# Output stage rebuilt around three-token runs: the residual is parked in DRAM, reloaded in a 128-partition layout, mixed into eight PSUM banks and stored in longer rows

A Trainium2 kernel in raw Bass, reviewed for correctness before it was run.

## The reference

~~~python
import numpy as np
import jax
import jax.numpy as jnp
def _softmax(x, axis=-1):
    return jax.nn.softmax(x, axis=axis)
def _gelu(x):
    return jax.nn.gelu(x, approximate=True)
def _silu(x):
    return jax.nn.silu(x)
def _sigmoid(x):
    return jax.nn.sigmoid(x)
def _layernorm(x, axis=-1, eps=1e-05):
    m = jnp.mean(x, axis=axis, keepdims=True)
    v = jnp.var(x, axis=axis, keepdims=True)
    return (x - m) / jnp.sqrt(v + eps)
def _scatter_add(tgt, idx, src, axis=0):
    return tgt.at[idx].add(src)
def _segment_sum(src, seg, n):
    return jax.ops.segment_sum(src, seg, n)
kernel_name = 'mk_audio_tower_d1_tok_audfeat512_r4_6cce78'
def setup_inputs(seed: int=0):
    np.random.seed(seed)
    _w = jnp.asarray
    def _rec_inputs():
        import jax
        import jax.numpy as jnp
        _rk = jax.random.key(seed)
        x = -7.10856e-05 + 0.999911 * jax.random.normal(jax.random.fold_in(_rk, 1), (64, 750, 128), jnp.float32)
        return x
    x = _rec_inputs()
    def _L0_tok_setup():
        import jax, jax.numpy as jnp
        import numpy as np
        import math
        B, T, D = (32, 1024, 128)
        P, S = (16, 8)
        E = 128
        def _compute_patch_pad(T, P, S):
            if T <= 0:
                return 0
            if T < P:
                return P - T
            n_patches = math.ceil((T - P) / S) + 1
            return max(0, (n_patches - 1) * S + P - T)
        key = jax.random.key(seed)
        k1, k2, k3 = jax.random.split(key, 3)
        x = jax.random.normal(k1, (B, T, D), dtype=jnp.float32)
        bound = 1.0 / math.sqrt(P * D)
        W = jax.random.uniform(k2, (E, P * D), dtype=jnp.float32, minval=-bound, maxval=bound)
        b = jax.random.uniform(k3, (E,), dtype=jnp.float32, minval=-bound, maxval=bound)
        return {'x': x, 'W': W, 'b': b}
    _L0_tok_all = _L0_tok_setup()
    _L0_tok_in = {k: v for k, v in _L0_tok_all.items() if k in ('W', 'b')}
    del _L0_tok_all
    def _L0_attn_setup():
        import jax, jax.numpy as jnp
        import numpy as np
        import math
        DIM = 128
        HEADS = 8
        DIM_HEAD = 64
        INNER = HEADS * DIM_HEAD
        B = 2
        N = 512
        def _alibi_slopes(heads):
            def pow2(n):
                start = 2 ** (-2 ** (-(math.log2(n) - 3)))
                return [start * start ** i for i in range(n)]
            if math.log2(heads).is_integer():
                return pow2(heads)
            cp2 = 2 ** math.floor(math.log2(heads))
            return pow2(cp2) + pow2(2 * cp2)[0::2][:heads - cp2]
        def _proj(xp, w1, wd):
            y = jnp.einsum('ed,bdn->ben', w1, xp)
            y = wd[None, :, 0:1] * y[..., :-2] + wd[None, :, 1:2] * y[..., 1:-1] + wd[None, :, 2:3] * y[..., 2:]
            return y
        def _split_heads(y, b, n):
            return y.reshape(b, HEADS, DIM_HEAD, n).transpose(0, 1, 3, 2)
        key = jax.random.key(seed)
        ks = jax.random.split(key, 9)
        s = 0.02
        return {'x': jax.random.normal(ks[0], (B, N, DIM), dtype=jnp.float32), 'gamma': jnp.ones((DIM,), jnp.float32), 'beta': jnp.zeros((DIM,), jnp.float32), 'wq1': jax.random.normal(ks[1], (INNER, DIM), jnp.float32) * s, 'wqd': jax.random.normal(ks[2], (INNER, 3), jnp.float32) * s, 'wk1': jax.random.normal(ks[3], (INNER, DIM), jnp.float32) * s, 'wkd': jax.random.normal(ks[4], (INNER, 3), jnp.float32) * s, 'wv1': jax.random.normal(ks[5], (INNER, DIM), jnp.float32) * s, 'wvd': jax.random.normal(ks[6], (INNER, 3), jnp.float32) * s, 'wout': jax.random.normal(ks[7], (DIM, INNER), jnp.float32) * s}
    _L0_attn_all = _L0_attn_setup()
    _L0_attn_in = {k: v for k, v in _L0_attn_all.items() if k in ('gamma', 'beta', 'wq1', 'wqd', 'wk1', 'wkd', 'wv1', 'wvd', 'wout')}
    del _L0_attn_all
    def _L0_ffn_setup():
        import jax, jax.numpy as jnp
        import numpy as np
        TOP_K = 2
        key = jax.random.key(seed)
        k1, k2, k3, k4 = jax.random.split(key, 4)
        B, S, D, F, E = (4, 128, 128, 512, 16)
        hidden_states = jax.random.normal(k1, (B, S, D), dtype=jnp.float32)
        gate_weight = jax.random.normal(k2, (E, D), dtype=jnp.float32) * 0.02
        w1 = jax.random.normal(k3, (E, F, D), dtype=jnp.float32) * 0.02
        w2 = jax.random.normal(k4, (E, D, F), dtype=jnp.float32) * 0.02
        return {'hidden_states': hidden_states, 'gate_weight': gate_weight, 'w1': w1, 'w2': w2}
    _L0_ffn_all = _L0_ffn_setup()
    _L0_ffn_in = {k: v for k, v in _L0_ffn_all.items() if k in ('gate_weight', 'w1', 'w2')}
    del _L0_ffn_all
    return {'x': x, 'L0_tok_W': _L0_tok_in['W'], 'L0_tok_b': _L0_tok_in['b'], 'L0_attn_gamma': _L0_attn_in['gamma'], 'L0_attn_beta': _L0_attn_in['beta'], 'L0_attn_wq1': _L0_attn_in['wq1'], 'L0_attn_wqd': _L0_attn_in['wqd'], 'L0_attn_wk1': _L0_attn_in['wk1'], 'L0_attn_wkd': _L0_attn_in['wkd'], 'L0_attn_wv1': _L0_attn_in['wv1'], 'L0_attn_wvd': _L0_attn_in['wvd'], 'L0_attn_wout': _L0_attn_in['wout'], 'L0_ffn_gate_weight': _L0_ffn_in['gate_weight'], 'L0_ffn_w1': _L0_ffn_in['w1'], 'L0_ffn_w2': _L0_ffn_in['w2']}
def reference(x, L0_tok_W, L0_tok_b, L0_attn_gamma, L0_attn_beta, L0_attn_wq1, L0_attn_wqd, L0_attn_wk1, L0_attn_wkd, L0_attn_wv1, L0_attn_wvd, L0_attn_wout, L0_ffn_gate_weight, L0_ffn_w1, L0_ffn_w2):
    import jax
    import jax.numpy as jnp
    def _L0_tok_ref(x, W, b):
        import jax, jax.numpy as jnp
        import numpy as np
        import math
        B, T, D = (32, 1024, 128)
        P, S = (16, 8)
        E = 128
        def _compute_patch_pad(T, P, S):
            if T <= 0:
                return 0
            if T < P:
                return P - T
            n_patches = math.ceil((T - P) / S) + 1
            return max(0, (n_patches - 1) * S + P - T)
        Bx, Tx, Dx = x.shape
        pad = _compute_patch_pad(Tx, P, S)
        if pad > 0:
            x = jnp.pad(x, ((0, 0), (0, pad), (0, 0)))
        T_pad = x.shape[1]
        Np = (T_pad - P) // S + 1
        idx = jnp.arange(Np)[:, None] * S + jnp.arange(P)[None, :]
        patches = x[:, idx, :]
        Wr = W.reshape(E, Dx, P)
        tokens = jnp.einsum('bnpd,edp->bne', patches, Wr) + b
        return tokens
    def _L0_attn_ref(x, gamma, beta, wq1, wqd, wk1, wkd, wv1, wvd, wout):
        import jax, jax.numpy as jnp
        import numpy as np
        import math
        DIM = 128
        HEADS = 8
        DIM_HEAD = 64
        INNER = HEADS * DIM_HEAD
        B = 2
        N = 512
        def _alibi_slopes(heads):
            def pow2(n):
                start = 2 ** (-2 ** (-(math.log2(n) - 3)))
                return [start * start ** i for i in range(n)]
            if math.log2(heads).is_integer():
                return pow2(heads)
            cp2 = 2 ** math.floor(math.log2(heads))
            return pow2(cp2) + pow2(2 * cp2)[0::2][:heads - cp2]
        def _proj(xp, w1, wd):
            y = jnp.einsum('ed,bdn->ben', w1, xp)
            y = wd[None, :, 0:1] * y[..., :-2] + wd[None, :, 1:2] * y[..., 1:-1] + wd[None, :, 2:3] * y[..., 2:]
            return y
        def _split_heads(y, b, n):
            return y.reshape(b, HEADS, DIM_HEAD, n).transpose(0, 1, 3, 2)
        b, n, d = x.shape
        scale = DIM_HEAD ** (-0.5)
        mu = jnp.mean(x, axis=-1, keepdims=True)
        var = jnp.var(x, axis=-1, keepdims=True)
        xn = (x - mu) / jnp.sqrt(var + 1e-05) * gamma + beta
        xp = jnp.pad(xn.transpose(0, 2, 1), ((0, 0), (0, 0), (2, 0)))
        q = _split_heads(_proj(xp, wq1, wqd), b, n) * scale
        k = _split_heads(_proj(xp, wk1, wkd), b, n)
        v = _split_heads(_proj(xp, wv1, wvd), b, n)
        sim = jnp.einsum('bhid,bhjd->bhij', q, k)
        slopes = jnp.asarray(_alibi_slopes(HEADS), dtype=sim.dtype)
        idx = jnp.arange(n)
        bias = -jnp.abs(idx[None, :] - idx[:, None]).astype(sim.dtype)
        sim = sim + bias[None, None] * slopes[None, :, None, None]
        causal = jnp.triu(jnp.ones((n, n), bool), 1)
        sim = jnp.where(causal[None, None], -jnp.finfo(sim.dtype).max, sim)
        attn = jax.nn.softmax(sim, axis=-1)
        out = jnp.einsum('bhij,bhjd->bhid', attn, v)
        out = out.transpose(0, 2, 1, 3).reshape(b, n, INNER)
        return out @ wout.T
    def _L0_ffn_ref(hidden_states, gate_weight, w1, w2):
        import jax, jax.numpy as jnp
        import numpy as np
        TOP_K = 2
        B, S, D = hidden_states.shape
        E = gate_weight.shape[0]
        x = hidden_states.reshape(-1, D)
        gate_logits = x @ gate_weight.T
        top_vals, top_idx = jax.lax.top_k(gate_logits, TOP_K)
        routing_w = jax.nn.softmax(top_vals, axis=-1)
        mask = jnp.any(top_idx[:, :, None] == jnp.arange(E)[None, None, :], axis=1)
        h = jax.nn.silu(jnp.einsum('td,efd->tef', x, w1))
        counts = jnp.sum(mask, axis=0)
        h_sum = jnp.einsum('tef,te->ef', h, mask.astype(h.dtype))
        h_mean = h_sum / jnp.maximum(counts, 1)[:, None].astype(h.dtype)
        y_mean = jnp.einsum('ef,edf->ed', h_mean, w2)
        y_mean = jnp.where((counts > 0)[:, None], y_mean, 0.0)
        out = jnp.einsum('tk,tkd->td', routing_w, y_mean[top_idx])
        return out.reshape(B, S, D)
    h = _L0_tok_ref(x, L0_tok_W, L0_tok_b)
    h = h + _L0_attn_ref(_layernorm(h, axis=-1), L0_attn_gamma, L0_attn_beta, L0_attn_wq1, L0_attn_wqd, L0_attn_wk1, L0_attn_wkd, L0_attn_wv1, L0_attn_wvd, L0_attn_wout)
    h = h + _L0_ffn_ref(_layernorm(h, axis=-1), L0_ffn_gate_weight, L0_ffn_w1, L0_ffn_w2)
    return h
_drawn_inputs = setup_inputs
def setup_inputs(seed=0):
    import zlib
    import numpy as np
    out = dict(_drawn_inputs(seed))
    spreads = {'L0_attn_gamma': (1.0, 0.6), 'L0_attn_beta': (0.0, 0.8)}
    factors = {'L0_attn_wq1': 8.0,
     'L0_attn_wqd': 8.0,
     'L0_attn_wk1': 8.0,
     'L0_attn_wkd': 8.0,
     'L0_attn_wv1': 8.0,
     'L0_attn_wvd': 8.0,
     'L0_attn_wout': 8.0,
     'L0_ffn_gate_weight': 4.966,
     'L0_ffn_w1': 6.077,
     'L0_ffn_w2': 4.783}
    for name, (base, spread) in spreads.items():
        noise = np.random.default_rng([zlib.crc32(name.encode()), seed]).standard_normal(out[name].shape)
        drawn = base * np.exp(spread * noise) if base else spread * noise
        out[name] = jnp.asarray(drawn.astype(out[name].dtype))
    for name, factor in factors.items():
        out[name] = (out[name] * factor).astype(out[name].dtype)
    return out
~~~

## The kernel before

This version passed the check below.

Parts that the change does not touch are left out, as marked.

~~~python
from contextlib import ExitStack
import concourse.bass as bass
from concourse import mybir
F32 = mybir.dt.float32
F32R = mybir.dt.float32r
BF16 = mybir.dt.bfloat16
I32 = mybir.dt.int32
U32 = mybir.dt.uint32
ALU = mybir.AluOpType
ACT = mybir.ActivationFunctionType
AXX = mybir.AxisListType.X
B, T, D = 64, 750, 128
P, S = 16, 8
NT = 93
MR = NT + 1
H, DH = 8, 64
E, F = 16, 512
EPS = 1e-5
GB = 4
NG = B // GB
GM = GB * MR
PIECE = 2 * GM
NPIECE = NG * GB
GT = GB * NT
QB = H * DH // 128
NBLK = 3 * QB
CAP = B * NT + 128
ROWS = E * CAP + 128
NTILE = (2 * B * NT + E * 127) // 128
FB = F // 128
ROUND, QUAD = 12, 4
FULL_AFTER = 11
EARLY = 36
NRE = 24
W1P = E * F // (2 * GB)
ESTRIDE = 32
FIRST = 8
EINV = 0.36787944117144233
C_IOTA, C_BASE, C_TILE, C_BLK, C_REP, C_END = 0, E, 2 * E, 2 * E + 1, 2 * E + 1 + GB, 2 * E + 1 + GB + 128
def build(nc, x, w_tok, b_tok, gamma, beta, wq, wk, wv, cq, ck, cv, w_out, w_gate, w1, w2,
          c_ident, c_bias, c_tri, c_misc, out):
    rows = nc.dram_tensor("expert_rows", [ROWS, D], F32, kind="Internal").ap()
    ctx = ExitStack()
    with ctx:
        def sb(name, shape, dt=F32):
            return ctx.enter_context(nc.sbuf_tensor(name, shape, dt))
        def sem(name):
            return ctx.enter_context(nc.semaphore(name))
        with ExitStack() as phase0:
            first_raw = {q: phase0.enter_context(nc.sbuf_tensor(f"x_first_raw{q}", [D, PIECE], F32)) for q in range(2, FIRST)}
            first_pair = {q: [phase0.enter_context(nc.sbuf_tensor(f"x_first_{part}{q}", [D, PIECE + 2], F32R))
                              for part in ("hi", "lo")] for q in range(2, FIRST)}
        w1s = sb("w1s", [D, E * F])
        mean = sb("mean", [128, FB, E * ESTRIDE])
        rwT = sb("rwT", [128, NG * NT])
        vrow = [sb(f"vrow{u}", [NT, H, DH]) for u in range(2)]
        hn = [sb(f"hn{u}", [NT, GB, D]) for u in range(2)]
        hnT = sb("hnT", [D, GT])
        hot = sb("hot", [NT, 2 * GB, E])
        sel = sb("sel", [NT, 2 * GB, E])
        wsel = sb("wsel", [NT, 2 * GB, E])
        btok = sb("btok", [D, 1])
        gam = sb("gam", [D, 1])
        bet = sb("bet", [D, 1])
# ... lines 65 to 68 left out
        bias = sb("bias", [NT, 2, GT], BF16)
        ident16 = sb("ident16", [128, 128], BF16)
        tri = sb("tri", [NT, NT], BF16)
        ones16 = sb("ones16", [NT, 128], BF16)
        misc = sb("misc", [128, C_END])
        half = sb("half", [NT, GB])
        einv = sb("einv", [NT, GB])
        zeros = sb("zeros", [128, D])
        tokT = sb("tokT", [D, GT])
        resid = sb("resid", [NT, B * D])
        stat = sb("stat", [NT, GB, 6])
        mv = sb("mv", [NT, GB, 2])
        veps = sb("veps", [NT, GB])
        rstd = sb("rstd", [NT, GB])
        nmean = sb("nmean", [NT, GB])
        shift = sb("shift", [NT, GB])
        xn = sb("xn", [NT, GB, D])
        xnT = sb("xnT", [D, GT])
        qkv = [sb(f"qkv{u}", [128, NBLK, GB, NT]) for u in range(2)]
# ... lines 88 to 109 left out
        slot = [sb(f"slot{u}", [NT, 2 * GB], I32) for u in range(2)]
        rw = sb("rw", [NT, GB, ESTRIDE])
        cnt = sb("cnt", [128, E])
        cnti = sb("cnti", [128, E], I32)
        cntt = sb("cntt", [128, E], I32)
        tcol = sb("tcol", [128, 8])
        taili = sb("taili", [1, E], I32)
        cnt_e, fl_e, tend_e, past_e, used_e, ones_e = (sb(f"{name}_e", [128, E]) for name in
                                                       ("cnt", "fl", "tend", "past", "used", "ones"))
        cnti_e, cntt_e = (sb(f"{name}_e", [128, E], I32) for name in ("cnti", "cntt"))
        tcol_e = sb("tcol_e", [128, 8])
        tab_e = sb("tab_e", [1, 2 * 128], I32)
        NR, NX, NO = 6, 4, 2
        DOWN_COLS = 128 // ESTRIDE
        OUT_ROWS = ((0, 80), (80, NT))
        AHEAD = 3
        late = [qkv[u][:].rearrange("p k b n -> p (k b n)") for u in range(2)]
        act = [late[0][:, k * F:(k + 1) * F] for k in range(NX)]
        wtile = [late[0][:, (NX + k) * F:(NX + k + 1) * F] for k in range(NX)]
        part = sb("part", [128, NTILE, FB])
        act_e = act + [late[1][:, k * F:(k + 1) * F] for k in range(3)] + [late[1][:, 2336:2336 + F]]
        NA = len(act_e)
        partT = late[1][:, 512:1024]
        ymix = late[1][:, 2 * GB * D:2 * GB * D + D]
        spare = late[1][:, 3 * GB * D:]
        ysb = spare[:, 1924:1924 + D]
        with ExitStack() as phase1:
            def split_sb(name, shape):
                return tuple(phase1.enter_context(nc.sbuf_tensor(f"{name}_{part}", shape, F32R)) for part in ("hi", "lo"))
            x_hi, x_lo = zip(*(split_sb(f"x{u}", [D, PIECE + 2]) for u in range(2)))
            x_raw = [phase1.enter_context(nc.sbuf_tensor(f"x_raw{u}", [D, PIECE], F32)) for u in range(2)]
            wtok_hi, wtok_lo = split_sb("wtok", [D, GB, 4, D])
            wqkv_hi, wqkv_lo = split_sb("wqkv", [D, NBLK, 128])
            xnT_hi, xnT_lo = zip(*(split_sb(f"xnT{u}", [D, GT]) for u in range(2)))
        xs = [sb(f"xs{k}", [128, D]) for k in range(NR)]
        xsE = [sb(f"xsE{k}", [128, D]) for k in range(NRE)]
        xsQ = [sb(f"xsQ{u}", [D, QUAD * 128]) for u in range(2)]
        xsT = [xsQ[0][:, k * 128:(k + 1) * 128] for k in range(NX)]
        w2s = [sb(f"w2_{j}", [128, E, D]) for j in range(FB)]
        owner = spare[:, 280:280 + E]
        tab = spare[0:1, 500:500 + 2 * 128].bitcast(I32)
        ntl, mine, tend, past, pastt, invc = (spare[:, 400 + k * E:400 + (k + 1) * E] for k in range(6))
        psTP = ctx.enter_context(nc.psum_tensor("psTP", [128, 4, 512], F32))
        psSO = ctx.enter_context(nc.psum_tensor("psSO", [128, 4, 512], F32))
        psTok, psP, psV = psTP[:, 0, :], [psTP[:, 1, :], psTP[:, 2, :]], psTP[:, 3, :]
        psS, psO = psSO[:, 0:2, :], psSO[:, 2:4, :]
        psMix = [psTP, psSO]
        psWout = psO[:NT, 0, 384:512]
        psLate = psP[1][:NT, 384:512]
        psTot = psO[:, 1, 0:E]
        psRT = psV[:, 384:384 + NT]
        psPT = [psO[:NT, 0, 0:GT], psV[:NT, 0:GT]]
        psHn = psO[:, 1, 0:GT]
        psGate = psO[:NT, 1, 384:448]
        psRank = psO[:NT, 1, 448:512]
        idxf = psO[:NT, 1, 384:392].rearrange("p (k b) -> p k b", k=2)
        wden = psO[:NT, 1, 392:396]
        wts = psO[:NT, 1, 396:404].rearrange("p (k b) -> p k b", k=2)
        slotf = psO[:NT, 1, 404:412]
        def sums(t):
            if not isinstance(t, int) or t <= NG:
                return psS[:NT, :, 4 * NT:4 * NT + 4], psS[:NT, :, 4 * NT + 4:4 * NT + 8]
            bank = psTok if t == NG + 1 else psP[0]
            return tuple(bank[:NT, at:at + 8].rearrange("p (a h) -> p a h", a=2) for at in (496, 504))
        psOut = [psX4[:NT, :, :] for psX4 in psMix]
        psX = [psS[:, 0, :], psS[:, 1, :], psV, psTok]
        psUp = [psO[:, 0, :], psO[:, 1, :], psP[0], psP[1]]
        x_in = [sem(f"x_in{u}") for u in range(2)]
        x_first = {k: sem(f"x_first{k}") for k in range(1, FIRST // 2)}
        small_in, attn_w_in, proj_w_in, expert_w_in, zero_tile_out = (
            sem("small_in"), sem("attn_w_in"), sem("proj_w_in"), sem("expert_w_in"), sem("zero_tile_out"))
        tok_w_in = [sem(f"tok_w_in{s}") for s in range(GB)]
        late_w_in = sem("late_w_in")
        wtok_hi_done, wtok_lo_done, wqkv_hi_done, wqkv_lo_done, pads_ready = (
            sem("wtok_hi_done"), sem("wtok_lo_done"), sem("wqkv_hi_done"), sem("wqkv_lo_done"), sem("pads_ready"))
        half_ready = sem("half_ready")
        consts_ready, zeros_ready, taps_ready, bias_cast, rwzero_ready = (
            sem("consts_ready"), sem("zeros_ready"), sem("taps_ready"), sem("bias_cast"), sem("rwzero_ready"))
        x_hi_done, x_lo_done = sem("x_hi_done"), sem("x_lo_done")
        tap_mm, tok_evac, tok_tr, res_evac = sem("tap_mm"), sem("tok_evac"), sem("tok_tr"), sem("res_evac")
# ... lines 190 to 216 left out
        early_step, early_tcol, early_mm, early_table = (
            sem("early_step"), sem("early_tcol"), sem("early_mm"), sem("early_table"))
        xs_in = [sem(f"xs_in{k}") for k in range(NR)]
        xs_early = [sem(f"xs_early{k}") for k in range(NRE)]
        xs_tr, xs_evac, up_mm, silu_done, sum_mm = (
            sem("xs_tr"), sem("xs_evac"), sem("up_mm"), sem("silu_done"), sem("sum_mm"))
        w_dve_ready, w_act_ready, tile_sum, part_tr, part_evac, mean_ready, down_mm, y_evac, y_rep, ymix_ready = (
            sem("w_dve_ready"), sem("w_act_ready"), sem("tile_sum"), sem("part_tr"), sem("part_evac"), sem("mean_ready"),
            sem("down_mm"), sem("y_evac"), sem("y_rep"), sem("ymix_ready"))
        mean_zero, mix_mm, out_add = sem("mean_zero"), sem("mix_mm"), sem("out_add")
        out_done = [sem(f"out_done{p}") for p in range(2)]
        ACT_PIECES = {(0, 0): (2, 3), (0, 1): (4,), (0, 2): (5,), (0, 3): (6,), (1, 0): (7,), (1, 1): (), (1, 2): ()}
        POOL_PIECES = {**ACT_PIECES, (0, 0): (1, 2), (0, 1): (3, 4)}
        iota = misc[:NT, C_IOTA:C_IOTA + E]
        def heads(psum, width):
            return psum[:NT, :, 0:4 * width].rearrange("p a (h c) -> p a h c", c=width)
        def wait(eng, s, value):
            if isinstance(value, int) and value <= 0:
                return
            eng.wait_ge(s, value)
        passed = sem("passed")
        def raw(q):
            if isinstance(q, int) and 2 <= q < FIRST:
                return first_raw[q][:, :]
            return None
        def x_pair(q, u):
            if isinstance(q, int) and q in first_pair:
                return first_pair[q]
            return x_hi[u], x_lo[u]
        def wait_x(eng, t, s):
            q = t * GB + s
# ... lines 248 to 267 left out
        WARM = 22
        FULL = Stage([True] * 6)
        LOOP_FROM, LOOP_PAIRS = 6, (NG - 8) // 2
        LAST_T = NG + 4
# ... lines 272 to 279 left out
        def fetch_tiles(eng, first):
# ... lines 281 to 285 left out
            def fetch(i, k):
                start = eng.value_load(tab[0:1, bass.ds(i, 1)], min_val=0, max_val=E * CAP)
                wait(eng, xs_tr, i - (NR - 1))
                eng.dma_start(xs[k][:, :], rows[bass.ds(start, 128), :]).then_inc(xs_in[k], 16)
            for k in range(first, NR, 2):
                fetch(EARLY + k, k)
            with eng.Fori(EARLY // NR + 1, NTILE // NR) as r:
                for k in range(first, NR, 2):
                    fetch(r * NR + k, k)
        def fetch_early(eng, first, count):
            if first == 0:
                eng.wait_ge(early_table, 1)
                for u in range(2):
                    eng.wait_ge(scattered[u], 16 * 2 * GB * ((FULL_AFTER + 1 - u) // 2))
            for i in range(first, first + count):
                start = eng.value_load(tab_e[0:1, i:i + 1], min_val=0, max_val=E * CAP)
                wait(eng, xs_tr, i - (NRE - 1))
                eng.dma_start(xsE[i % NRE][:, :], rows[bass.ds(start, 128), :]).then_inc(xs_early[i % NRE], 16)
        BY_ACT = (1, 3, 6, 8, 11)
        def copies(k):
            return k % ROUND in BY_ACT
        def run_tiles(eng, body):
            for k in range(ROUND):
                body(EARLY // ROUND, k)
            with eng.Fori(EARLY // ROUND + 1, NTILE // ROUND - 1) as r:
                for k in range(ROUND):
                    body(r, k)
            for k in range(ROUND):
                body(NTILE // ROUND - 1, k)
        def exists(i):
            return not isinstance(i, int) or i < NTILE
        def expert(eng, copy, i, k, done):
            table = tab_e if isinstance(i, int) and i < EARLY else tab
            at = eng.value_load(table[0:1, bass.ds(i + 128, 1)], min_val=0, max_val=(E - 1) * F)
            wait_apart(eng, up_mm, i - (NX - 1))
            copy(wtile[k % NX][:, :], w1s[:, bass.ds(at, F)]).then_inc(done, 1)
        def at(t, s, *slots):
            return isinstance(t, int) and (t - NG, s) in slots
        def late_slot(t, s):
            return at(t, s, (2, 0), (2, 1), (2, 2), (2, 3), (3, 0))
        LAST_QUADS = range(4, EARLY // QUAD)
        TABLE_QUAD = 4
        def copies_early(i):
            return i % ROUND in BY_ACT or 2 * QUAD <= i < 3 * QUAD
        ACT_EARLY = sum(copies_early(i) for i in range(EARLY))
        def tails(eng):
            for e in range(E):
                start = eng.value_load(taili[0:1, e:e + 1], min_val=0, max_val=E * CAP)
                eng.dma_start(rows[bass.ds(start, 128), :], zeros[:, :]).then_inc(tails_out, 16)
        def store(eng, part):
            lo, hi = OUT_ROWS[part]
            for g in range(NG):
                eng.wait_ge(out_add, g + 1)
                eng.dma_start(out[g * GB:(g + 1) * GB, lo:hi, :].rearrange("b t d -> t b d"),
                              resid[lo:hi, g * GB * D:(g + 1) * GB * D].rearrange("t (b d) -> t b d", d=D))\
                    .then_inc(out_done[part], 16)
            eng.wait_ge(out_done[part], 16 * NG)
        block = ctx.enter_context(nc.Block())
        @block.sync
        def _(sp):
            def load(q, u):
                sp.dma_start(x_raw[u][:, :], x[:, bass.ds(q * PIECE, PIECE)]).then_inc(x_in[u], 16)
            for u in range(2):
                load(u, u)
            for q in range(2, 4):
                sp.dma_start(raw(q), x[:, q * PIECE:(q + 1) * PIECE]).then_inc(x_first[q // 2], 16)
            for dst, src in ((btok[:, :], b_tok), (ident[:, :], c_ident), (gam[:, :], gamma), (bet[:, :], beta),
                             (misc[:, :], c_misc)):
                sp.dma_start(dst, src).then_inc(small_in, 16)
            def load_first(q):
                sp.dma_start(raw(q), x[:, q * PIECE:(q + 1) * PIECE]).then_inc(x_first[q // 2], 16)
            load_first(4)
            for dst, src in ((wqkv_raw[:, 0:QB, :], wq), (wqkv_raw[:, QB:2 * QB, :], wk), (wqkv_raw[:, 2 * QB:, :], wv),
                             (taps[:, 0:QB, :], cq), (taps[:, QB:2 * QB, :], ck), (taps[:, 2 * QB:, :], cv)):
                sp.dma_start(dst, src).then_inc(proj_w_in, 16)
            for q in range(5, FIRST):
                load_first(q)
            for q in range(FIRST, FIRST + 2):
                sp.wait_ge(x_lo_done, q - FIRST + 1)
                load(q, q % 2)
            for dst, src in ((bias32[:, :], c_bias), (tri32[:, :], c_tri), (wout[:, :, :], w_out), (wgate[:, :], w_gate)):
                sp.dma_start(dst, src).then_inc(attn_w_in, 16)
            with sp.Fori(FIRST // 2, NPIECE // 2 - 1) as r:
                for u in range(2):
                    sp.wait_ge(x_lo_done, r * 2 + (u + 1))
                    load(r * 2 + (u + 2), u)
            sp.wait_ge(tap_mm, NPIECE)
            sp.dma_start(w2s[0][:, :, :], w2[:, 0, :, :]).then_inc(late_w_in, 16)
            sp.wait_ge(zeros_ready, 1)
            sp.dma_start(rows[E * CAP:ROWS, :], zeros[:, :]).then_inc(zero_tile_out, 16)
            fetch_early(sp, 0, NRE)
            sp.wait_ge(proj_mm, NG * NBLK)
            for j in range(1, FB):
                sp.dma_start(w2s[j][:, :, :], w2[:, j, :, :]).then_inc(late_w_in, 16)
            fetch_early(sp, NRE, EARLY - NRE)
            sp.wait_ge(tail_ready, 1)
            tails(sp)
            fetch_tiles(sp, 0)
            store(sp, 0)
        @block.tensor
        def _(pe):
            def split_product(dst, w_hi, w_lo, x_hi, x_lo, start, stop):
                nc.tensor.matmul(dst, w_hi, x_hi, start=start, stop=False)
                nc.tensor.matmul(dst, w_hi, x_lo, start=False, stop=False)
                return nc.tensor.matmul(dst, w_lo, x_hi, start=False, stop=stop)
            def tok_taps(t, s, first, count):
                if first == 0:
# ... lines 393 to 396 left out
                    if s == 0:
                        wait(pe, tok_evac, t)
                hi, lo = x_pair(t * GB + s, s % 2)
                for j in range(first, first + count):
                    at = (j // 2) * GM + j % 2
# ... lines 402 to 406 left out
            def proj(t, u, f, k):
# ... lines 408 to 417 left out
                split_product(psP[(k + 1) % 2][:, 0:GT], wqkv_hi[:, k, :], wqkv_lo[:, k, :], xnT_hi[u][:, :], xnT_lo[u][:, :],
                              start=True, stop=True).then_inc(proj_mm, 1)
            def weights_ready_early(i):
                by_act = sum(copies_early(q) for q in range(i + 1))
# ... lines 422 to 432 left out
            def turn_quad(q):
                wait(pe, xs_evac, QUAD * q)
                for c in range(QUAD):
                    i = q * QUAD + c
                    pe.wait_ge(xs_early[i % NRE], 16 * (i // NRE + 1))
                    nc.tensor.transpose(psTok[:, c * 128:(c + 1) * 128], xsE[i % NRE][:, :], ident[:, :]).then_inc(xs_tr, 1)
            def up_quad(q, first, count):
                for c in range(first, first + count):
# ... lines 441 to 444 left out
                    if i < 2:
                        pe.wait_ge(conv_done, NG * NBLK)
                        pe.wait_ge(res_add, B - 1)
                    for j in range(FB):
                        mm = nc.tensor.matmul(psP[i % 2][:, j * 128:(j + 1) * 128], wtile[i % NX][:, j * 128:(j + 1) * 128],
# ... lines 450 to 470 left out
            def turn_prob(t, f, s, n):
# ... lines 472 to 474 left out
                else:
                    wait(pe, res_add, n - 1)
                pe.wait_ge(v_evac, n)
                if f.scat and s == 1:
# ... lines 479 to 505 left out
            def out_product(n, dst):
                pe.wait_ge(a_evac, n)
                if dst is psLate:
                    pe.wait_ge(res_add, n - 1)
                for j in range(QB):
                    mm = nc.tensor.matmul(dst, attnT[:, j, :], wout[:, j, :],
# ... lines 512 to 620 left out
            def turn(r, k):
                i = r * ROUND + k
                pe.wait_ge(xs_in[k % NR], (r - EARLY // ROUND) * (16 * ROUND // NR) + (16 * (k // NR) + 16))
                wait(pe, xs_evac, i - (NX - 1))
                nc.tensor.transpose(psX[k % NX][:, 0:128], xs[k % NR][:, :], ident[:, :]).then_inc(xs_tr, 1)
            def up(r, k):
                i = r * ROUND + k
                weights_ready(r, k)
                pe.wait_ge(xs_evac, i + 1)
                wait(pe, silu_done, i - (NX - 1))
                for j in range(FB):
                    mm = nc.tensor.matmul(psUp[k % NX][:, j * 128:(j + 1) * 128], wtile[k % NX][:, j * 128:(j + 1) * 128],
                                          xsT[k % NX][:, :], start=True, stop=True)
                mm.then_inc(up_mm, 1)
            def tile(r, k):
                if exists(r * ROUND + (k + AHEAD)):
                    turn(r, k + AHEAD)
# ... lines 638 to 640 left out
            for q in LAST_QUADS:
# ... lines 642 to 649 left out
                if q == TABLE_QUAD:
                    pe.wait_ge(tcol_ready, 1)
                    pe.wait_ge(rwT_evac, NG)
                    for c in range(2):
                        mm = nc.tensor.matmul(psV[0:1, c * 128:(c + 1) * 128], tcol[:, c:c + 1], ident[:, :],
# ... lines 655 to 665 left out
            for j in range(FB):
                mm = nc.tensor.matmul(psV[:, j * E:(j + 1) * E], partT[:NTILE, j * 128:(j + 1) * 128],
                                      owner[:NTILE, :], start=True, stop=True)
            mm.then_inc(sum_mm, 1)
            pe.wait_ge(mean_ready, 1)
            pe.wait_ge(late_w_in, 16 * FB)
            for q in range(E // DOWN_COLS):
                for j in range(FB):
                    for c in range(DOWN_COLS):
                        e = q * DOWN_COLS + c
                        mm = nc.tensor.matmul(psTok[c * ESTRIDE:(c + 1) * ESTRIDE, 0:D],
                                              mean[:, j, e * ESTRIDE:(e + 1) * ESTRIDE], w2s[j][:, e, :],
                                              start=(q == 0 and j == 0), stop=(q == E // DOWN_COLS - 1 and j == FB - 1))
            mm.then_inc(down_mm, 1)
            pe.wait_ge(y_evac, 1)
            nc.tensor.matmul(psV[:, 128:256], misc[:, C_REP:C_REP + 128], ysb[:, :], start=True,
                             stop=True).then_inc(y_rep, 1)
            pe.wait_ge(ymix_ready, 1)
            def mix(g, u):
                wait(pe, out_add, g - (NO - 1))
                for b in range(GB):
                    mm = nc.tensor.matmul(psOut[u][:, b, 0:D], rwT[b * ESTRIDE:(b + 1) * ESTRIDE, g * NT:(g + 1) * NT],
                                          ymix[b * ESTRIDE:(b + 1) * ESTRIDE, :], start=True, stop=True)
                mm.then_inc(mix_mm, 1)
            for g in range(NG):
                mix(g, g % NO)
        @block.scalar
        def _(ac):
            for s in range(GB):
                ac.dma_start(wtok_raw[:, s, :, :], w_tok[:, s, :, :]).then_inc(tok_w_in[s], 16)
            def high(q, u):
                src = raw(q)
                if src is None:
                    wait(ac, tap_mm, q - 1)
                    src = x_raw[u][:, :]
# ... lines 701 to 746 left out
            def step(t, u, f):
                for s in range(GB):
# ... lines 749 to 820 left out
                    if at(t, s, (2, 3)):
                        ac.wait_ge(early_table, 1)
                        ac.wait_ge(expert_w_in, 16 * 2 * GB)
                        ac.wait_ge(v_tr, (NG - 1) * GB)
                        ac.wait_ge(s_mm, (NG - 1) * GB)
                    if f.norm and s == 3:
                        wait(ac, xnT_evac, t)
# ... lines 828 to 847 left out
                    if f.scat and s == 0:
                        wait(ac, rwT_tr, t - 4)
                        nc.scalar.activation(rwT[:, bass.ds((t - 5) * NT, NT)], psRT, ACT.Copy).then_inc(rwT_evac, 1)
            run(ac, step)
            def silu(i, k):
                ac.wait_ge(up_mm, i + 1)
                wait(ac, tile_sum, i - (NX - 1))
                nc.scalar.activation(act[k][:, :], psUp[k][:, :], ACT.Silu).then_inc(silu_done, 1)
            def xs_copy(i, k):
                ac.wait_ge(xs_tr, i + 1)
                wait(ac, up_mm, i - (NX - 1))
                nc.scalar.activation(xsT[k][:, :], psX[k][:, 0:128], ACT.Copy).then_inc(xs_evac, 1)
            def tile(r, k):
                i = r * ROUND + k
                if exists(i + AHEAD):
                    xs_copy(i + AHEAD, (k + AHEAD) % NX)
                silu(i, k % NX)
                if exists(i + NX) and copies(k + NX):
                    expert(ac, lambda d, w: nc.scalar.activation(d, w, ACT.Copy), i + NX, k + NX, w_act_ready)
            quad_copy(4)
            silu_quad(3, 2, 2)
# ... lines 869 to 871 left out
                silu_quad(q, 0, 2)
                if q + 1 in LAST_QUADS:
                    quad_copy(q + 1)
                    silu_quad(q, 2, 2)
            xs_copy(EARLY, 0)
            xs_copy(EARLY + 1, 1)
            silu_quad(LAST_QUADS[-1], 2, 1)
            xs_copy(EARLY + 2, 2)
            silu_quad(LAST_QUADS[-1], 3, 1)
            run_tiles(ac, tile)
            store(ac, 1)
        @block.vector
        def _(dve):
            nc.vector.memset(zeros[:, :], 0.0).then_inc(zeros_ready, 1)
            nc.vector.memset(rw[:, :, :], 0.0).then_inc(rwzero_ready, 1)
            dve.wait_ge(zeros_ready, 1)
            for buf in x_hi + x_lo:
                nc.vector.tensor_copy(buf[:, PIECE:PIECE + 2], zeros[:, 0:2]).then_inc(pads_ready, 1)
            for s in range(GB):
# ... lines 891 to 897 left out
            nc.vector.tensor_copy(base[0][:, :], misc[:, C_BASE:C_BASE + E]).then_inc(consts_ready, 1)
            dve.wait_ge(rwzero_ready, 1)
            dve.wait_ge(consts_ready, 1)
            def conv(t, u, k):
# ... lines 902 to 904 left out
                nc.vector.scalar_tensor_tensor(dst[:, :, 1:NT], src[:, :, 0:NT - 1], taps[:, k, 1:2], dst[:, :, 1:NT],
                                               ALU.mult, ALU.add).then_inc(tap1_done, 1)
                wait(dve, tap1_done, (t - 2) * NBLK + (k + 1))
                nc.vector.scalar_tensor_tensor(dst[:, :, 2:NT], src[:, :, 0:NT - 2], taps[:, k, 0:1], dst[:, :, 2:NT],
                                               ALU.mult, ALU.add).then_inc(conv_done, 1)
            def residual(n, src):
                dve.wait_ge(out_mm, n)
                res = resid[:, bass.ds((n - 1) * D, D)]
                nc.vector.tensor_tensor(res, src, res, ALU.add).then_inc(res_add, 1)
            def stats(g, stat, mv, s_stat, s_mv):
                for b in range(GB):
# ... lines 916 to 926 left out
            def early_piece(s):
# ... lines 928 to 941 left out
                if s == 2:
# ... lines 943 to 945 left out
                    early_link(nc.vector.tensor_scalar(tcol_e[:, 0:1], tcol_e[:, 3:4], float(CAP), tcol_e[:, 6:7],
                                                       ALU.mult, ALU.add))
                    nc.vector.tensor_scalar(tcol_e[:, 1:2], tcol_e[:, 3:4], float(F), None, ALU.mult).then_inc(early_tcol, 1)
                if s == 3:
                    early_link(nc.vector.tensor_scalar(tcol_e[:, 5:6], tile_no, float(EARLY), None, ALU.is_lt))
# ... lines 951 to 960 left out
            def first_weights():
                dve.wait_ge(expert_w_in, 16 * 2 * GB)
                dve.wait_ge(v_tr, (NG - 1) * GB)
                for k in range(NX):
                    if not copies_early(k):
# ... lines 966 to 972 left out
            def step(t, u, f):
                for s in range(GB):
# ... lines 975 to 1003 left out
                    if f.gate and s == 1:
                        wait(dve, res_add, (t - 3) * GB)
                        stats(t - 4, stat2, mv2, ln2_stat, ln2_mv)
                    if at(t, s, (3, 1)):
# ... lines 1008 to 1068 left out
            def rank(g, u):
                wait(dve, rank_mm, g + 1)
                was = base[u]
                nc.vector.tensor_tensor(psRank.rearrange("p (b e) -> p b e", e=E),
                                        psRank.rearrange("p (b e) -> p b e", e=E),
                                        was[:NT, :].unsqueeze(1).broadcast_to([NT, GB, E]), ALU.add)\
                    .then_inc(pos_done, 1)
                nc.vector.tensor_tensor(base[1 - u][:, :], was[:, :], psTot, ALU.add).then_inc(base_done, 1)
            def place(g, u):
                wait(dve, egap_done, g + 1)
                nc.vector.tensor_scalar(wden, egap[:, :], 1.0, None, ALU.add).then_inc(wden_done, 1)
                wait(dve, wden_done, g + 1)
                nc.vector.reciprocal(wts[:, 0, :], wden).then_inc(w0_done, 1)
# ... lines 1082 to 1088 left out
                wait(dve, sel_done, g + 1)
                nc.vector.tensor_reduce(slotf, sel[:, :, :], AXX, ALU.add).then_inc(slotf_done, 1)
                wait(dve, w1_done, g + 1)
                nc.vector.tensor_tensor(wsel[:, :, :], hot[:, :, :],
                                        wts.rearrange("p k b -> p (k b)").unsqueeze(2)
                                        .broadcast_to([NT, 2 * GB, E]), ALU.mult).then_inc(wsel_done, 1)
                wait(dve, slotf_done, g + 1)
                nc.vector.tensor_copy(slot[u][:, :], slotf).then_inc(slot_done, 1)
                wait(dve, wsel_done, g + 1)
                wait(dve, rwT_evac, g)
                nc.vector.tensor_reduce(rw[:, :, 0:E], wsel[:, :, :].rearrange("p (k b) e -> p b e k", k=2), AXX, ALU.add)\
                    .then_inc(rw_done, 1)
                wait(dve, base_done, g + 1)
            run(dve, step)
            steps = [0]
            def link(ins):
                steps[0] += 1
                ins.then_inc(dve_step, 1)
                dve.wait_ge(dve_step, steps[0])
            last = base[NG % 2]
            nc.vector.tensor_copy(taili[:, :], last[0:1, :]).then_inc(tail_ready, 1)
            sum_quad(2, 1, 3)
            link(nc.vector.tensor_tensor(cnt[:, :], last[:, :], misc[:, C_BASE:C_BASE + E], ALU.subtract))
            link(nc.vector.tensor_scalar(cnti[:, :], cnt[:, :], 127.0, None, ALU.add))
            link(nc.vector.tensor_scalar(cntt[:, :], cnti[:, :], 7, None, ALU.arith_shift_right))
            link(nc.vector.tensor_copy(ntl[:, :], cntt[:, :]))
            link(nc.vector.tensor_tensor(ntl[:, :], ntl[:, :], used_e[:, :], ALU.subtract))
            link(nc.vector.tensor_tensor_scan(tend[:, :], ones_e[:, :], ntl[:, :], float(EARLY), ALU.mult, ALU.add))
            link(nc.vector.tensor_scalar(past[:, :], tend[:, :], misc[:, C_TILE:C_TILE + 1], None, ALU.is_le))
            link(nc.vector.tensor_reduce(tcol[:, 3:4], past[:, :], AXX, ALU.add))
            link(nc.vector.tensor_tensor(pastt[:, :], past[:, :], tend[:, :], ALU.mult))
            link(nc.vector.tensor_reduce(tcol[:, 4:5], pastt[:, :], AXX, ALU.max))
# ... lines 1121 to 1132 left out
            link(nc.vector.tensor_scalar(tcol[:, 0:1], tcol[:, 3:4], float(CAP), tcol[:, 6:7], ALU.mult, ALU.add))
            nc.vector.tensor_scalar(invc[:, :], cnt[:, :], 1.0, None, ALU.max).then_inc(tcol_ready, 1)
            dve.wait_ge(tcol_ready, 1)
            link(nc.vector.reciprocal(invc[:, :], invc[:, :]))
# ... lines 1137 to 1140 left out
            for q in range(TABLE_QUAD + 1, EARLY // QUAD):
                sum_quad(q)
                if q == EARLY // QUAD - 2:
                    nc.vector.memset(mean[:, :, :], 0.0).then_inc(mean_zero, 1)
            def tile(r, k):
                i = r * ROUND + k
                tile_total(i, act[k % NX])
                if exists(i + NX) and not copies(k + NX):
                    expert(dve, nc.vector.tensor_copy, i + NX, k + NX, w_dve_ready)
            run_tiles(dve, tile)
            dve.wait_ge(part_tr, 1)
            nc.vector.tensor_copy(partT[:NTILE, :], psTok[:NTILE, :]).then_inc(part_evac, 1)
            dve.wait_ge(sum_mm, 1)
            dve.wait_ge(mean_zero, 1)
            nc.vector.tensor_tensor(mean[:, :, 0:E * ESTRIDE:ESTRIDE + 1], psV[:, 0:FB * E].rearrange("p (j e) -> p j e", e=E),
                                    invc[:, :].unsqueeze(1).broadcast_to([128, FB, E]), ALU.mult)\
                .then_inc(mean_ready, 1)
            dve.wait_ge(down_mm, 1)
            nc.vector.tensor_copy(ysb[:, :], psTok[:, 0:D]).then_inc(y_evac, 1)
            dve.wait_ge(y_rep, 1)
            nc.vector.tensor_copy(ymix[:, :], psV[:, 128:256]).then_inc(ymix_ready, 1)
            for g in range(NG):
                dve.wait_ge(mix_mm, g + 1)
                res = resid[:, g * GB * D:(g + 1) * GB * D]
                res = res.rearrange("t (b d) -> t b d", d=D)
                nc.vector.tensor_tensor(res, psOut[g % NO][:, :, 0:D], res, ALU.add).then_inc(out_add, 1)
        @block.gpsimd
        def _(pool):
            def low(q, u):
                pool.wait_ge(x_hi_done, q + 1)
                src = x_raw[u][:, :] if raw(q) is None else raw(q)
                hi, lo = x_pair(q, u)
                nc.gpsimd.tensor_tensor(lo[:, 0:PIECE], src, hi[:, 0:PIECE].bitcast(F32), ALU.subtract)\
                    .then_inc(x_lo_done, 1)
            def constants():
# ... lines 1176 to 1196 left out
            def step(t, u, f):
                for s in range(GB):
# ... lines 1199 to 1238 left out
                    if at(t, s, (3, 3)):
                        pool.wait_ge(gap_done, NG)
                        nc.gpsimd.tensor_tensor(egap[:, :], einv[:, :], gap[:, :], ALU.pow).then_inc(egap_done, 1)
                        scatter(t - 5, u, 5, 3)
# ... lines 1243 to 1252 left out
def kernel(**inputs):
# ... lines 1254 to 1292 left out
    for name, a in data.items():
        a = np.ascontiguousarray(a)
        arrays[f"in_{name}"] = a
        args.append(nc.dram_tensor(f"in_{name}", a.shape, mybir.dt.from_np(a.dtype), kind="ExternalInput").ap())
    args.append(nc.dram_tensor("out_0", (B, NT, D), F32, kind="ExternalOutput").ap())
# ... lines 1298 to 1301 left out
~~~

## The change

The final mix and store work on a layout in which each partition holds three consecutive tokens of one batch, so that a store row is 1536 bytes and each add covers 128 partitions. The finished residual is copied to a DRAM buffer `parked`. It is reloaded into `resid3` just before the last round of tiles. The mix matmuls pick every third routing column per 32-row tile and rotate over eight banks, and three padding columns on `rwT` feed the unused 32nd row of each tile in the last group.

~~~diff
--- before.py
+++ after.py
@@ -39,8 +39,9 @@
 C_IOTA, C_BASE, C_TILE, C_BLK, C_REP, C_END = 0, E, 2 * E, 2 * E + 1, 2 * E + 1 + GB, 2 * E + 1 + GB + 128
 def build(nc, x, w_tok, b_tok, gamma, beta, wq, wk, wv, cq, ck, cv, w_out, w_gate, w1, w2,
           c_ident, c_bias, c_tri, c_misc, out):
     rows = nc.dram_tensor("expert_rows", [ROWS, D], F32, kind="Internal").ap()
+    parked = nc.dram_tensor("parked", [B, NT, D], F32, kind="Internal").ap()
     ctx = ExitStack()
     with ctx:
         def sb(name, shape, dt=F32):
             return ctx.enter_context(nc.sbuf_tensor(name, shape, dt))
@@ -51,9 +52,9 @@
             first_pair = {q: [phase0.enter_context(nc.sbuf_tensor(f"x_first_{part}{q}", [D, PIECE + 2], F32R))
                               for part in ("hi", "lo")] for q in range(2, FIRST)}
         w1s = sb("w1s", [D, E * F])
         mean = sb("mean", [128, FB, E * ESTRIDE])
-        rwT = sb("rwT", [128, NG * NT])
+        rwT = sb("rwT", [128, NG * NT + 3])
         vrow = [sb(f"vrow{u}", [NT, H, DH]) for u in range(2)]
         hn = [sb(f"hn{u}", [NT, GB, D]) for u in range(2)]
         hnT = sb("hnT", [D, GT])
         hot = sb("hot", [NT, 2 * GB, E])
@@ -74,9 +75,13 @@
         half = sb("half", [NT, GB])
         einv = sb("einv", [NT, GB])
         zeros = sb("zeros", [128, D])
         tokT = sb("tokT", [D, GT])
-        resid = sb("resid", [NT, B * D])
+        resid_all = sb("resid", [128, B * D])
+        resid = resid_all[:NT, :]
+        RUN = 3
+        PARTS = NT // RUN
+        resid3 = resid_all[:, 0:NG * RUN * D].rearrange("p (g c) -> p g c", g=NG)
         stat = sb("stat", [NT, GB, 6])
         mv = sb("mv", [NT, GB, 2])
         veps = sb("veps", [NT, GB])
         rstd = sb("rstd", [NT, GB])
@@ -118,11 +123,10 @@
                                                        ("cnt", "fl", "tend", "past", "used", "ones"))
         cnti_e, cntt_e = (sb(f"{name}_e", [128, E], I32) for name in ("cnti", "cntt"))
         tcol_e = sb("tcol_e", [128, 8])
         tab_e = sb("tab_e", [1, 2 * 128], I32)
-        NR, NX, NO = 6, 4, 2
+        NR, NX, NO = 6, 4, 8
         DOWN_COLS = 128 // ESTRIDE
-        OUT_ROWS = ((0, 80), (80, NT))
         AHEAD = 3
         late = [qkv[u][:].rearrange("p k b n -> p (k b n)") for u in range(2)]
         act = [late[0][:, k * F:(k + 1) * F] for k in range(NX)]
         wtile = [late[0][:, (NX + k) * F:(NX + k + 1) * F] for k in range(NX)]
@@ -152,9 +156,8 @@
         psTP = ctx.enter_context(nc.psum_tensor("psTP", [128, 4, 512], F32))
         psSO = ctx.enter_context(nc.psum_tensor("psSO", [128, 4, 512], F32))
         psTok, psP, psV = psTP[:, 0, :], [psTP[:, 1, :], psTP[:, 2, :]], psTP[:, 3, :]
         psS, psO = psSO[:, 0:2, :], psSO[:, 2:4, :]
-        psMix = [psTP, psSO]
         psWout = psO[:NT, 0, 384:512]
         psLate = psP[1][:NT, 384:512]
         psTot = psO[:, 1, 0:E]
         psRT = psV[:, 384:384 + NT]
@@ -170,9 +173,9 @@
             if not isinstance(t, int) or t <= NG:
                 return psS[:NT, :, 4 * NT:4 * NT + 4], psS[:NT, :, 4 * NT + 4:4 * NT + 8]
             bank = psTok if t == NG + 1 else psP[0]
             return tuple(bank[:NT, at:at + 8].rearrange("p (a h) -> p a h", a=2) for at in (496, 504))
-        psOut = [psX4[:NT, :, :] for psX4 in psMix]
+        psOut = [ps4[:, k, 0:RUN * D] for ps4 in (psTP, psSO) for k in range(4)]
         psX = [psS[:, 0, :], psS[:, 1, :], psV, psTok]
         psUp = [psO[:, 0, :], psO[:, 1, :], psP[0], psP[1]]
         x_in = [sem(f"x_in{u}") for u in range(2)]
         x_first = {k: sem(f"x_first{k}") for k in range(1, FIRST // 2)}
@@ -223,8 +226,9 @@
         w_dve_ready, w_act_ready, tile_sum, part_tr, part_evac, mean_ready, down_mm, y_evac, y_rep, ymix_ready = (
             sem("w_dve_ready"), sem("w_act_ready"), sem("tile_sum"), sem("part_tr"), sem("part_evac"), sem("mean_ready"),
             sem("down_mm"), sem("y_evac"), sem("y_rep"), sem("ymix_ready"))
         mean_zero, mix_mm, out_add = sem("mean_zero"), sem("mix_mm"), sem("out_add")
+        parked_out, parked_in = sem("parked_out"), sem("parked_in")
         out_done = [sem(f"out_done{p}") for p in range(2)]
         ACT_PIECES = {(0, 0): (2, 3), (0, 1): (4,), (0, 2): (5,), (0, 3): (6,), (1, 0): (7,), (1, 1): (), (1, 2): ()}
         POOL_PIECES = {**ACT_PIECES, (0, 0): (1, 2), (0, 1): (3, 4)}
         iota = misc[:NT, C_IOTA:C_IOTA + E]
@@ -303,14 +307,16 @@
                 eng.dma_start(xsE[i % NRE][:, :], rows[bass.ds(start, 128), :]).then_inc(xs_early[i % NRE], 16)
         BY_ACT = (1, 3, 6, 8, 11)
         def copies(k):
             return k % ROUND in BY_ACT
-        def run_tiles(eng, body):
+        def run_tiles(eng, body, last=None):
             for k in range(ROUND):
                 body(EARLY // ROUND, k)
             with eng.Fori(EARLY // ROUND + 1, NTILE // ROUND - 1) as r:
                 for k in range(ROUND):
                     body(r, k)
+            if last:
+                last()
             for k in range(ROUND):
                 body(NTILE // ROUND - 1, k)
         def exists(i):
             return not isinstance(i, int) or i < NTILE
@@ -332,15 +338,28 @@
             for e in range(E):
                 start = eng.value_load(taili[0:1, e:e + 1], min_val=0, max_val=E * CAP)
                 eng.dma_start(rows[bass.ds(start, 128), :], zeros[:, :]).then_inc(tails_out, 16)
         def store(eng, part):
-            lo, hi = OUT_ROWS[part]
-            for g in range(NG):
-                eng.wait_ge(out_add, g + 1)
-                eng.dma_start(out[g * GB:(g + 1) * GB, lo:hi, :].rearrange("b t d -> t b d"),
-                              resid[lo:hi, g * GB * D:(g + 1) * GB * D].rearrange("t (b d) -> t b d", d=D))\
-                    .then_inc(out_done[part], 16)
+            for g in range(0, NG, 2):
+                eng.wait_ge(out_add, g + 2)
+                for b in (2 * part, 2 * part + 1):
+                    eng.dma_start(by_runs(out, b)[:, g:g + 2, :],
+                                  resid3[b * ESTRIDE:b * ESTRIDE + PARTS, g:g + 2, :]).then_inc(out_done[part], 16)
             eng.wait_ge(out_done[part], 16 * NG)
+        def by_runs(dram, b):
+            return dram.rearrange("(g b) (p r) d -> b p g (r d)", b=GB, r=RUN)[b]
+        def park(eng, g):
+            eng.wait_ge(res_add, (g + GB) * GB)
+            eng.dma_start(parked[g * GB:(g + GB) * GB, :, :].rearrange("n t d -> t n d"),
+                          resid[:, g * GB * D:(g + GB) * GB * D].rearrange("t (n d) -> t n d", d=D))\
+                .then_inc(parked_out, 16)
+        def unpark(eng):
+            eng.wait_ge(parked_out, 16 * (NG // GB))
+            for b in range(GB):
+                eng.dma_start(resid3[b * ESTRIDE:b * ESTRIDE + PARTS, :, :], by_runs(parked, b)).then_inc(parked_in, 16)
+            filler = parked.rearrange("n t d -> (n t d)")[0:NG * RUN * D].rearrange("(o c) -> o c", o=1)
+            for p in (3 * ESTRIDE - 1, 4 * ESTRIDE - 1):
+                eng.dma_start(resid_all[p:p + 1, 0:NG * RUN * D], filler).then_inc(parked_in, 16)
         block = ctx.enter_context(nc.Block())
         @block.sync
         def _(sp):
             def load(q, u):
@@ -372,13 +391,16 @@
             sp.wait_ge(tap_mm, NPIECE)
             sp.dma_start(w2s[0][:, :, :], w2[:, 0, :, :]).then_inc(late_w_in, 16)
             sp.wait_ge(zeros_ready, 1)
             sp.dma_start(rows[E * CAP:ROWS, :], zeros[:, :]).then_inc(zero_tile_out, 16)
+            for g in range(0, NG - GB, GB):
+                park(sp, g)
             fetch_early(sp, 0, NRE)
             sp.wait_ge(proj_mm, NG * NBLK)
             for j in range(1, FB):
                 sp.dma_start(w2s[j][:, :, :], w2[:, j, :, :]).then_inc(late_w_in, 16)
             fetch_early(sp, NRE, EARLY - NRE)
+            park(sp, NG - GB)
             sp.wait_ge(tail_ready, 1)
             tails(sp)
             fetch_tiles(sp, 0)
             store(sp, 0)
@@ -680,13 +702,17 @@
             pe.wait_ge(y_evac, 1)
             nc.tensor.matmul(psV[:, 128:256], misc[:, C_REP:C_REP + 128], ysb[:, :], start=True,
                              stop=True).then_inc(y_rep, 1)
             pe.wait_ge(ymix_ready, 1)
+            pe.wait_ge(rwzero_ready, 2)
             def mix(g, u):
                 wait(pe, out_add, g - (NO - 1))
-                for b in range(GB):
-                    mm = nc.tensor.matmul(psOut[u][:, b, 0:D], rwT[b * ESTRIDE:(b + 1) * ESTRIDE, g * NT:(g + 1) * NT],
-                                          ymix[b * ESTRIDE:(b + 1) * ESTRIDE, :], start=True, stop=True)
+                for r in range(RUN):
+                    for b in range(GB):
+                        rows_b = slice(b * ESTRIDE, (b + 1) * ESTRIDE)
+                        mm = nc.tensor.matmul(psOut[u][rows_b, r * D:(r + 1) * D],
+                                              rwT[rows_b, g * NT + r:g * NT + r + ESTRIDE * RUN - RUN + 1:RUN],
+                                              ymix[rows_b, :], start=True, stop=True)
                 mm.then_inc(mix_mm, 1)
             for g in range(NG):
                 mix(g, g % NO)
         @block.scalar
@@ -877,9 +903,9 @@
             xs_copy(EARLY + 1, 1)
             silu_quad(LAST_QUADS[-1], 2, 1)
             xs_copy(EARLY + 2, 2)
             silu_quad(LAST_QUADS[-1], 3, 1)
-            run_tiles(ac, tile)
+            run_tiles(ac, tile, lambda: unpark(ac))
             store(ac, 1)
         @block.vector
         def _(dve):
             nc.vector.memset(zeros[:, :], 0.0).then_inc(zeros_ready, 1)
@@ -1098,8 +1124,9 @@
                 wait(dve, rwT_evac, g)
                 nc.vector.tensor_reduce(rw[:, :, 0:E], wsel[:, :, :].rearrange("p (k b) e -> p b e k", k=2), AXX, ALU.add)\
                     .then_inc(rw_done, 1)
                 wait(dve, base_done, g + 1)
+            nc.vector.memset(rwT[:, NG * NT:], 0.0).then_inc(rwzero_ready, 1)
             run(dve, step)
             steps = [0]
             def link(ins):
                 steps[0] += 1
@@ -1158,13 +1185,12 @@
             dve.wait_ge(down_mm, 1)
             nc.vector.tensor_copy(ysb[:, :], psTok[:, 0:D]).then_inc(y_evac, 1)
             dve.wait_ge(y_rep, 1)
             nc.vector.tensor_copy(ymix[:, :], psV[:, 128:256]).then_inc(ymix_ready, 1)
+            dve.wait_ge(parked_in, 16 * (GB + 2))
             for g in range(NG):
                 dve.wait_ge(mix_mm, g + 1)
-                res = resid[:, g * GB * D:(g + 1) * GB * D]
-                res = res.rearrange("t (b d) -> t b d", d=D)
-                nc.vector.tensor_tensor(res, psOut[g % NO][:, :, 0:D], res, ALU.add).then_inc(out_add, 1)
+                nc.vector.tensor_tensor(resid3[:, g, :], psOut[g % NO], resid3[:, g, :], ALU.add).then_inc(out_add, 1)
         @block.gpsimd
         def _(pool):
             def low(q, u):
                 pool.wait_ge(x_hi_done, q + 1)
~~~

## The check

The check is the build for the chip, then a run in the instruction-level simulator with its race detector on. The run must end, and the outputs must be finite and agree with the reference within bounds. The ways it can end:

A. it passes
B. a data race: two accesses to the same memory (SBUF, PSUM or DRAM) that nothing orders, a PSUM bank conflict among them
C. a semaphore race: a wait that different increments can meet, or an increment or clear that is not ordered with a wait and can change what the wait sees
D. deadlock or hang: instructions wait on each other for ever, whether the build finds the cycle, the simulator stops, or the run times out
E. NaN or inf turns up in an output or on the way
F. wrong values: finite, but they differ from the reference by more than the check allows
G. a read of memory that was never written or still holds another tile's data, or an access out of bounds
H. the build refuses the kernel: no space, an operand or instruction that the hardware rules do not allow, or a check of the builder such as low-precision accumulation
I. the chip stops the program with an error

## The review, before the run

**Parking.** `park` waits `res_add >= (g + GB) * GB`, which is 16, 32, 48 and 64. Each wait covers exactly the 16 batches that its DMA reads. Four DMAs give `parked_out` = 64, and `unpark` waits `16 * (NG // GB)` = 64. Neither the first three parks nor the last one on `sp` wait on anything that `sp` issues later. No cycle seen.

**Reload.** `unpark` overwrites `resid` late on ACT. By then ACT has consumed `up_mm` for tiles gathered after the scatters, so the second layernorm's reads are behind it. Six DMAs give `parked_in` = 96, and DVE waits `16 * (GB + 2)` = 96.

**Coverage of `resid3`.** The loads fill partitions 0–30, 32–62, 64–94 and 96–126. Partitions 31 and 63 keep finite old `resid` rows, and 95 and 127 get the filler. The 128-partition add reads nothing unwritten.

**Mix.** The slice runs from `g*NT + r` to `g*NT + r + 93` in steps of 3, which is 32 columns. Its largest index is 15·93 + 2 + 93 = 1490, and `rwT` has 1491 columns. Outputs are 32 rows by 384 columns in one bank, one quadrant per `b`. Each matmul is its own group on disjoint columns, so a start that clears bits harms no data (the Trainium skill, "PSUM — Partial Sum Buffer").

**Banks.** With `NO = 8`, group 8 waits `out_add >= 1`, which is right. Bank 0 (`psTok`) is freed by `y_evac` and bank 3 (`psV`) by `ymix_ready`. The old mix also used all eight banks after the same waits.

**Store.** Eight trips of two DMAs per part give 256 = `16 * NG`. `out_add >= g + 2` covers both groups in each DMA.

**`rwzero_ready`.** DVE waits for 1 before it issues the second increment, so a wait for 1 can only be met by the first. PE's wait for 2 is sound.

**Least trusted place:** `nc.vector.memset(rwT[:, NG * NT:], 0.0)`, placed before `run(dve, step)`. `rwT` is allocated after `phase0` closes, so it reuses the space of `first_raw` and `first_pair`.

Bytes per partition from the start of that region:
- `first_raw` takes 6 × 752 × 4 = 18048.
- `first_pair` takes twelve buffers of 754 × 4 = 3016 each, so the region ends at 54240.
- On the later side, `w1s` takes 32768 and `mean` takes 8192, so `rwT` starts at 40960.
- Its three tail columns lie at 40960 + 1488 × 4 = 46912 to 46924.
- (46912 − 18048) / 3016 = 9.57. Buffer 9 is the low half of piece 6, at 45192–48208. Padding buffers to 32 or 64 bytes leaves the same answer.

So the memset writes into `x_first_lo6` at the start of the kernel. Pool writes those bytes in `low(6, …)` at step (0, 3), and PE reads them at t = 1, s = 2.

For ordering, `low` waits only `x_hi_done >= q + 1`. ACT's `high(6)` takes its source from `raw(q)` and skips the `tap_mm` wait. Nothing visible makes ACT or Pool wait on DVE work issued after the memset. The only reader of the memset's increment is PE at the very end. In the other direction, DVE's preamble waits for weights and constants, never for `x_lo_done`. Neither order is enforced.

The other writes to `rwT` start at group t − 5, after pieces 2–7 are consumed, which is why the overlay was safe before. Numerically the damage is slight: three low-part columns zeroed, or leftover low parts feeding an unused row. The race detector should still object to two unordered writes from DVE and Pool. A fix is to clear the tail after the first pieces' taps, for instance behind `tap_mm >= FIRST`.

Residual doubt: an ordering edge could sit in the omitted step code, and the 12 extra bytes could strain SBUF.

A 0.13, B 0.74, C 0.02, D 0.02, E 0.01, F 0.02, G 0.03, H 0.03, I 0.00.

Forecast: B

## The result

The version failed with a data race.

~~~text
RaceCondition: Single-core race (core 0)
WRITE(x_first_lo6) without proper synchronization with prior op WRITE(rwT) which is DVE instruction #24, but this WRITE is only synchronized with DVE instructions through #0.
Prior Instruction I-8100 : DVE Memset wait:S[consts_ready]>=1 out=[dt.float32@rwT_set+1488:[[1491, 128], [1, 3]]] mode=Const constant=0  update:S[rwzero_ready]++1
Current Instruction I-10868 :  PL TensorTensor wait:S[x_hi_done]>=7 out=[dt.float32r@x_first_lo6_set:[[754, 128], [1, 752]]] in=[dt.float32@x_first_raw6_set:[[752, 128], [1, 752]], dt.float32@x_first_hi6_set:[[754, 128], [1, 752]]] op=AluOpType.subtract  update:S[x_lo_done]++1
~~~

## The repair

A later version passed the same check. Against the failing version:

~~~diff
--- before.py
+++ after.py
@@ -1119,20 +1119,20 @@
                                         wts.rearrange("p k b -> p (k b)").unsqueeze(2)
                                         .broadcast_to([NT, 2 * GB, E]), ALU.mult).then_inc(wsel_done, 1)
                 wait(dve, slotf_done, g + 1)
                 nc.vector.tensor_copy(slot[u][:, :], slotf).then_inc(slot_done, 1)
                 wait(dve, wsel_done, g + 1)
                 wait(dve, rwT_evac, g)
                 nc.vector.tensor_reduce(rw[:, :, 0:E], wsel[:, :, :].rearrange("p (k b) e -> p b e k", k=2), AXX, ALU.add)\
                     .then_inc(rw_done, 1)
                 wait(dve, base_done, g + 1)
+            run(dve, step)
             nc.vector.memset(rwT[:, NG * NT:], 0.0).then_inc(rwzero_ready, 1)
-            run(dve, step)
             steps = [0]
             def link(ins):
                 steps[0] += 1
                 ins.then_inc(dve_step, 1)
                 dve.wait_ge(dve_step, steps[0])
             last = base[NG % 2]
             nc.vector.tensor_copy(taili[:, :], last[0:1, :]).then_inc(tail_ready, 1)
             sum_quad(2, 1, 3)
             link(nc.vector.tensor_tensor(cnt[:, :], last[:, :], misc[:, C_BASE:C_BASE + E], ALU.subtract))
~~~

## Why

The faulty line is `nc.vector.memset(rwT[:, NG * NT:], 0.0).then_inc(rwzero_ready, 1)`, placed directly before `run(dve, step)`. It runs at the start of the kernel, while the memory under it belongs to something else.

`rwT` is allocated after the block `with ExitStack() as phase0:` closes, so its addresses reuse the phase-0 buffers. Without padding, and counting bytes per partition from the start of that region:

- `first_raw` is six buffers of 752 × 4 = 3008 bytes, 18048 in all.
- `first_pair` is twelve buffers of 754 × 4 = 3016 bytes, in the order hi, lo for each piece from 2 to 7.
- `w1s` takes 32768 and `mean` takes 8192, so `rwT` begins at 40960.
- Column 1488 lies at 40960 + 5952 = 46912.
- Buffer 9, the low half of piece 6, covers 45192 to 48208. The three new columns fall on its columns 430 to 432.

The tool names the same pair: `rwT_set+1488` with count 3, and `x_first_lo6`.

The second access is Pool's subtract in `low(q, u)`. Its wait, `pool.wait_ge(x_hi_done, q + 1)`, is 7 for q = 6, as printed in the message. `x_hi_done` reports that the high half of the piece is ready; it says nothing about a memset that DVE issues after its constants. The wait printed on the memset is `consts_ready`, and no visible DVE wait before it names `x_lo_done`. Its increment goes to `rwzero_ready`, and the only visible wait for the value 2 is PE's, just before the mix. So neither write waits for the other, and Pool is synchronised with DVE only "through #0" while the memset is DVE instruction #24.

The overlay was safe before the change. The only visible writes to `rwT` were ACT's evacuations into group t − 5, which come after the first pieces have been consumed. The three new columns were given a writer far earlier than that.

The repair moves the memset below `run(dve, step)`, and that move is the whole repair. DVE reaches the memset only after all its steps. Inside them `residual` waits with `dve.wait_ge(out_mm, n)`. PE produces `out_mm` after the token taps of earlier steps, and piece 6 is tapped at t = 1, s = 2. So Pool's write and PE's reads of the low half both come before the memset. Parts of that chain, the calls of `residual` among them, are in lines left out; the race detector found no gap in it when the repaired version passed.

This is a real ordering, not a silenced check. No new semaphore is needed. PE's `pe.wait_ge(rwzero_ready, 2)` still separates the memset from the mix, and ACT's `rwT` writes stop at column 1487. The parking, reload, mix and store code is unchanged between the failing and passing versions, so it has no part in this fault.

The evidence does not settle what the outputs would have been, because the run stopped at the race. The message also does not say whether PE's read of the same columns would have been reported next.

## On a chip

Nothing shown says that a chip would report this overlap in SBUF, and the outcome would depend on timing. If the memset landed between Pool's write and PE's read, three low-part columns of piece 6 would be zero and the token product there would lose some precision; if Pool wrote last, leftover values would sit in `rwT` columns that feed only the 32nd row of a tile, which `store` leaves out. This rests on the code and on the Trainium skill, "Trainium Architecture — The Big Picture", which says the engines run in parallel and are ordered only by semaphores; no chip run is shown.

## The review in hindsight

The forecast was right, and the review named the exact pair of writes. The deciding step was placing the tail of `rwT` by address: 46912 falls in the ninth-indexed 3016-byte buffer, the low half of piece 6. The follow-up asked what Pool waits for, found only `x_hi_done >= q + 1`, and noted that the memset's increment is read by PE alone at the end. The tool printed exactly that wait, with value 7.

One weakness is the suggested fix, "behind `tap_mm >= FIRST`", which gives no place in DVE's code. If that wait stood before `run(dve, step)`, DVE would hold there while PE, later at t = 1, s = 0, meets `wait(pe, tok_evac, t)`. Which engine raises `tok_evac` is in lines left out. If it is DVE inside its steps, the two would wait for each other. Placing the memset after `run(dve, step)`, as the repair does, avoids the question (the suggested form was not run).

## What to carry to other kernels

When a buffer is allocated after a scoped block closes, its addresses may still be live under the old names at run time, so every write to it needs an ordering after the last use of the buffers beneath the bytes it writes. When a change adds an early initialisation to such a buffer, compute the byte range it touches, find the old tenant, and look for a semaphore chain from that tenant's last access to the new write. A buffer that was safe because all its writes came late can lose that safety with one early memset, even one that clears a few columns. Moving the initialisation behind work that already depends on the old tenant can supply the order without a new semaphore.
